# A change to a kernel

A Trainium2 kernel in raw Bass. Each change is traced through the code before it is run; then its result is given, and at the end why.

## The inputs

The reference program's inputs, by name, type and shape:

~~~text
x: float32 [32, 128, 128]
ctx_768: float32 [32, 77, 96]
g_xattn: float32 [1]
g_ffn: float32 [1]
L0_xattn_norm_g: float32 [128]
L0_xattn_norm_b: float32 [128]
L0_xattn_tnorm_g: float32 [96]
L0_xattn_tnorm_b: float32 [96]
L0_xattn_Wq: float32 [128, 128]
L0_xattn_bq: float32 [128]
L0_xattn_Wk: float32 [96, 128]
L0_xattn_bk: float32 [128]
L0_xattn_Wv: float32 [96, 128]
L0_xattn_bv: float32 [128]
L0_ffn_w_router: float32 [128, 8]
L0_ffn_w1: float32 [8, 128, 128]
L0_ffn_w2: float32 [8, 128, 128]
~~~

## The kernel

This version passes the check below. Parts that the changes do not touch are left out, as marked.

~~~python
from contextlib import ExitStack
import concourse.bass as bass
from concourse import mybir
ALU = mybir.AluOpType
ACT = mybir.ActivationFunctionType
AX = mybir.AxisListType
F32 = mybir.dt.float32
F32R = mybir.dt.float32r
U32 = mybir.dt.uint32
G = 4
CH = 4
SPLITS = 2
SLOTS = 4
EPS = 1e-5
def landed(s, par, dmas=1):
    return dmas * (8 * (s - par) + 16)
def at(steps, n, name):
    return len(steps) * n + steps.index(name) + 1
AB_USES = [
    (-1, "turn2"), (0, "s1c2"), (-1, "route2"), (0, "s1d2"), (0, "mT2"), (0, "s1a3"), (0, "s1b3"),
    (-1, "turn3"), (0, "s1c3"), (-1, "route3"), (0, "s1d3"), (1, "v"), (0, "mT3"),
    (1, "s1a0"), (1, "s1b0"),
# ... lines 23 to 27 left out
AB_SHIFT = {name: -shift for shift, name in AB_USES}
def ab_order(step, tiles):
    return [name for shift, name in AB_USES
            if 0 <= step + shift < tiles and (name, step + shift) not in (("q", 0), ("q", 1))]
STATS = ["ctx_stats", "x_stats", "ctx_moments", "x_moments"]
NORM = ["ctx_normed", "x_normed"]
NORM_P = ["cvar_eps", "crstd", "var_eps", "rstd"]
MAXP = ["hi", "lo"]
POST = ["recip", "scaled", "x1", "stats", "moments", "normed"]
LATE = ["top", "x_lo"]
POST_P = ["var_eps", "rstd"]
GATE = ["diff", "index", "den", "idx_f", "eq1", "eq2", "second", "both", "gates"]
def flamingo_kernel(nc, x, ctx, g_xattn, g_ffn, norm_g, norm_b, tnorm_g, tnorm_b,
                    Wq, bq, Wk, bk, Wv, bv, w_router, w1, w2, out):
    B, T, D = x.shape
    N, L = ctx.shape[1:]
    E = w_router.shape[1]
    H = 16
    HD = D // H
    S = B // G
    GT = G * T
    NP = N + 1
    J = CH
    QROWS = J * HD
    QR = 3 * QROWS
    Q_DMAS = 3
    K_HI_DMAS, K_LO_DMAS, K_SHARED = 2 * J, J, 2
    MR = QR + SPLITS * J
    NC = H // CH
    VC = 2 * HD
    VT = 2 * VC
    SCALE = float(HD) ** -0.5
    GATE_CUTS = (0, 2, 5, E)
    assert T == 128 and D == 128 and S % 2 == 0 and S >= 6 and E == 8
    x_v = x.rearrange("(s g) t d -> s t g d", g=G)
    ctx_v = ctx.rearrange("(s g) n l -> s n g l", g=G)
    out_v = out.rearrange("(s g) t d -> s t g d", g=G)
    gates_dram = nc.dram_tensor("gates_scratch", [2, E, G, T], F32, kind="Internal").ap()
    with ExitStack() as stack:
        def sb(name, shape, dt=F32):
            return stack.enter_context(nc.sbuf_tensor(name, shape, dt))
        def sem(name):
            return stack.enter_context(nc.semaphore(name))
        def sems(name, n):
            return [sem(f"{name}{i}") for i in range(n)]
# ... lines 73 to 89 left out
        CONSTS, ONES, WEIGHTS = 11, 3, 3
        HW_WEIGHTS = 18
        NG, NB_, BQ, BK, TG, TB, GX, GF, BQS = range(9)
        def col(i, n=128):
            return vec[0:n, i:i + 1]
# ... lines 95 to 116 left out
        LR = NC + 1
# ... lines 118 to 142 left out
        def ps(name):
            return stack.enter_context(nc.psum_tensor(name, [128, 512], F32))
# ... lines 145 to 178 left out
        def apart(eng):
            eng.sem_inc(held_apart, 1)
        def ab(s, name):
            step = s + AB_SHIFT[name]
            k = sum(len(ab_order(t, S)) for t in range(-2, step)) + ab_order(step, S).index(name)
            return k % 2, k // 2 + 1
        def steps(step):
            for i in range(-2, S + 2):
                step(i, i % 2)
        def ffn_units(i, j):
            return ((i - 2, 0, (i - 2, 3), (None, 4, 5)), (i - 2, 0, (i - 2, 5), (None, 6, 7)),
                    (i - 1, 1, (i - 2, 7), (None, 0, 1)), (i - 1, 1, (i - 1, 1), (None, 2, 3)))[j]
        def slots(i, par):
            def batch(t, b):
                t, d, b = t + b // G, (b // G) % 2, b % G
                return (t, par ^ d, b) if exists(t) else None
            for j in range(SLOTS):
                near = {k: batch(i, j + k) for k in range(-3, 4)}
                nxt = (i + 1, 1 - par) if exists(i + 1) else None
                third = (i + 2, par) if exists(i + 2) else None
                sf, d, (sp, ep), experts = ffn_units(i, j)
                held = (sp, sp % 2, ep) if exists(sp) else None
                ffn = (sf, par ^ d, held, experts if exists(sf) else (None,) * 3)
                yield j, near, nxt, third, ffn
        def exists(t):
            return 0 <= t < S
# ... lines 205 to 211 left out
        def k_hi_landed(s, par):
            return landed(s, par, K_HI_DMAS) - 16 * K_SHARED
        def k_lo_landed(s, par):
            return landed(s, par, K_LO_DMAS) + 16 * K_SHARED
        def q_landed(s, par):
            return landed(s - 2, par, Q_DMAS)
        q_banks = [bank_h[0], bank_h[1], bank_y, bank_c]
        def last(t):
            return t == S - 1
        def spread(t):
            return exists(t) and not last(t)
        weigh_banks = [bank_c, bank_s2[0], bank_s2[1], bank_y]
        @block.sync
        def _(sp):
            def load(s, par):
                sp.dma_start(ctx_sb[:, par], ctx_v[s]).then_inc(first_in[par], 16)
                sp.dma_start(x_sb[:, par], x_v[s]).then_inc(first_in[par], 16)
# ... lines 229 to 254 left out
            def max_rows(s, par, j):
                bank, n = ab(s, f"mT{j}")
                sp.wait_ge(ab_taken[bank], n)
                sp.dma_start(qs[QR:MR, par, :, T * j:T * j + T].bitcast(F32),
                             mT[:, j % 2, :].bitcast(F32)).then_inc(m_in[j], 16)
            def spread_gates(s, par):
                sp.wait_ge(gates_copied, s + 1)
                sp.dma_start(gates_dram[par].rearrange("e b t -> (e b) t"), gatesT[:, :]).then_inc(g_stored[par], 16)
# ... lines 263 to 291 left out
            def step(i, par):
                for j, near, nxt, third, ffn in slots(i, par):
                    if near[2]:
                        max_rows(*near[2])
                    if j == 1 and spread(i - 1):
                        spread_gates(i - 1, 1 - par)
                        broadcast_gates(i - 1, 1 - par, 0)
                    if j == 2 and spread(i - 1):
                        broadcast_gates(i - 1, 1 - par, 1)
                        broadcast_gates(i - 1, 1 - par, 2)
# ... lines 302 to 317 left out
        def _(pe):
            def claim(s, name, free=False):
                bank, n = ab(s, name)
                if n > 1 and not free:
                    pe.wait_ge(ab_taken[bank], n - 1)
                return bank_ab[bank], ab_ready[bank]
            def transpose_ctx(s):
                pe.wait_ge(norm_d, at(NORM, s, "ctx_normed"))
                p, ready = claim(s, "ctxT")
                for b in range(G):
                    mm = nc.tensor.transpose(p[0:L, N * b:N * b + N], cn[:, b, :], ident[0:N, 0:N])
                mm.then_inc(ready, 1)
            def transpose_x(s):
                pe.wait_ge(norm_d, at(NORM, s, "x_normed"))
                p, ready = claim(s, "xT")
                for b in range(G):
                    mm = nc.tensor.transpose(p[:, T * b:T * b + T], xn[:, b, :], ident[:, :])
                mm.then_inc(ready, 1)
# ... lines 336 to 349 left out
            def keep_on(bank, n):
                for _ in range(n):
                    nc.tensor.matmul(bank[:, 0:2 * T].rearrange("p (o t) -> p o t", o=2), ident[:, :],
                                     ident[:, :].rearrange("p (o t) -> p o t", o=1).broadcast_to([128, 2, T]),
                                     start=True, stop=True)
# ... lines 355 to 379 left out
            def stacked(s, par):
                pe.wait_ge(k_stacked[par], k_hi_landed(s, par))
                pe.wait_ge(k_lo_stacked[par], k_lo_landed(s, par))
                if s >= 2:
                    pe.wait_ge(q_stacked[par], q_landed(s, par))
            def scores(s, par, j, c):
                if j == 0 and c == 0:
                    stacked(s, par)
                if j == 0 and s < 2:
                    pe.wait_ge(q_rows_made, NC * s + c + 1)
                p, ready = claim(s, f"s1{'abcd'[c]}{j}")
                nc.tensor.matmul(p[:, 0:J * NP].rearrange("t (i n) -> t i n", n=NP), qs[0:QR, par, c, T * j:T * j + T],
                                 ks[0:QR, par, c, :, NP * j:NP * j + NP], start=True, stop=True).then_inc(ready, 1)
            def max_turn(s, par, j):
                pe.wait_ge(max_d, at(MAXP, G * s + j, "lo"))
                p, ready = claim(s, f"mT{j}", True)
                nc.tensor.transpose(p[0:SPLITS * H, 0:T],
                                    m_parts[:, :, :, :].rearrange("t i a c -> t (i a c)").bitcast(F32),
                                    ident[:, :]).then_inc(ready, 1)
            def scoresT(s, par, j, c):
                if s < 2 and (j, c) == (0, 0):
                    pe.wait_ge(ones_in[par], 16 * J)
                if c == 0:
                    pe.wait_ge(m_in[j], 16 * s + 16)
                m = NC * (G * s + j) + c
                if m >= 2:
                    pe.wait_ge(p_done, m - 1)
                p = bank_s2[c % 2]
                for i in range(J):
                    mm = nc.tensor.matmul(p[0:N, T * i:T * i + T], ks[:, par, c, i, NP * j:NP * j + N],
                                          qs[:, par, c, T * j:T * j + T], start=True, stop=True)
                mm.then_inc(s2_ready, 1)
# ... lines 412 to 433 left out
            def turn_heads(s, par, j):
                n = G * s + j
                pe.wait_ge(o_taken, n + 1)
                for r in range(2, 4):
                    mm = nc.tensor.transpose(bank_c[:, T * r:T * r + T], oT[:, T * r - 2 * T:T * r - T], ident[:, :])
                mm.then_inc(o_turned, 1)
            def turn(s, par, j):
                pe.wait_ge(post_d, at(POST, G * s + j, "normed"))
                p, ready = claim(s, f"turn{j}", j != 1 and not last(s))
                nc.tensor.transpose(p[:, 0:T], xn2[:, :], ident[:, :]).then_inc(ready, 1)
            def route(s, par, j):
# ... lines 445 to 449 left out
                nc.tensor.matmul(p[:, 0:E], xT32[:, j % 2, :], wr[:, :], start=True, stop=True).then_inc(ready, 1)
            def gates_turn(s):
                pe.wait_ge(gate_d, at(GATE, s, "gates"))
                nc.tensor.transpose(bank_h[0][0:G * E, 0:T], gates[:, :, :].rearrange("t e b -> t (e b)"),
                                    ident[:, :]).then_inc(gates_turned, 1)
            def hidden(s, par, e):
                if (s, e) == (0, 0):
                    pe.wait_ge(experts_made, 3)
                if e == 0 and last(s):
                    pe.wait_ge(late_d, at(LATE, G * s + G - 1, "x_lo"))
                if e == 0 and not last(s):
                    pe.wait_ge(gates_copied, s + 1)
                p = bank_h[e % 2]
# ... lines 463 to 487 left out
            def closing(j, near, ffn):
                sf, pf, held, e = ffn
                if near[-1]:
                    turn(*near[-2])
                    for c in range(NC):
                        values(*near[-1], c)
                if e[1] is not None:
                    hidden(sf, pf, e[1])
                if held:
                    (output_alone if last(held[0]) else output)(*held)
                if near[-2] and not near[-1]:
                    turn(*near[-2])
                if near[-1]:
                    route(*near[-2])
                    turn_heads(*near[-1])
                if e[2] is not None:
                    hidden(sf, pf, e[2])
                if near[-2] and not near[-1]:
                    route(*near[-2])
                if e[1] is not None:
                    (output_alone if last(sf) else output)(sf, pf, e[1])
            def step(i, par):
                for j, near, nxt, third, ffn in slots(i, par):
                    sf, pf, held, e = ffn
                    output_of = output_alone if last(sf) else output
                    if i >= S:
                        closing(j, near, ffn)
                        continue
                    if near[-2]:
                        turn(*near[-2])
                    if held:
                        (output_alone if last(held[0]) else output)(*held)
                    if near[2]:
                        scores(*near[2], 2)
                    if near[-1]:
                        for c in range(NC):
                            values(*near[-1], c)
                    if near[-2]:
                        route(*near[-2])
                    if near[2]:
                        scores(*near[2], 3)
                    if near[0]:
                        scoresT(*near[0], 1)
                    if near[-1]:
                        turn_heads(*near[-1])
                    if e[0] is not None:
                        hidden(sf, pf, e[0])
                    if j == 3 and third:
                        project_keys(third[0])
                    if e[1] is not None:
                        hidden(sf, pf, e[1])
                    if near[0]:
                        scoresT(*near[0], 2)
                    if j == 1 and nxt:
                        project_values(nxt[0])
                    if i == -1 and j >= 2:
                        keep_on(bank_s2[1], 2)
                    if i == 0 or (i == 1 and j < 2):
                        keep_on(bank_h[0], 2)
                    if near[2]:
                        max_turn(*near[2])
                    if j == 3 and third:
                        (project_queries if i >= 0 else project_query_rows)(third[0])
                    if e[2] is not None:
                        hidden(sf, pf, e[2])
                    if near[0]:
                        scoresT(*near[0], 3)
                    if e[0] is not None:
                        output_of(sf, pf, e[0])
                    if j == 2 and third:
                        transpose_ctx(third[0])
                    if near[3]:
                        scores(*near[3], 0)
                    if (i, j) == (-1, 3):
                        keep_on(bank_s2[1], 4)
                    if near[1]:
                        scoresT(*near[1], 0)
                    if e[1] is not None and j != 2:
                        output_of(sf, pf, e[1])
                    if near[3]:
                        scores(*near[3], 1)
                    if i == 0 or (i == 1 and j < 2):
                        keep_on(bank_h[1], 2 if i else 1)
                    if e[1] is not None and j == 2:
                        output_of(sf, pf, e[1])
                    if j == 2 and third:
                        transpose_x(third[0])
                    if j == 1 and spread(i - 1):
                        gates_turn(i - 1)
                    if i == -1 and j in (1, 2):
                        keep_on(bank_s2[1], 1)
            steps(step)
        @block.scalar
        def _(act):
            def evacuate_xT(s):
                bank, n = ab(s, "xT")
                act.wait_ge(ab_ready[bank], n)
                nc.scalar.activation(xnT[:, :], bank_ab[bank][:, :], ACT.Identity, bias=col(NB_),
                                     scale=col(NG)).then_inc(ab_taken[bank], 1)
            def evacuate_ctxT(s):
                bank, n = ab(s, "ctxT")
                act.wait_ge(ab_ready[bank], n)
                nc.scalar.activation(cnT[0:L, :], bank_ab[bank][0:L, 0:G * N], ACT.Identity, bias=col(TB, L),
                                     scale=col(TG, L)).then_inc(ab_taken[bank], 1)
            def max_store(s, par, j):
                bank, k = ab(s, f"mT{j}")
                act.wait_ge(ab_ready[bank], k)
                nc.scalar.activation(mT[:, j % 2, :], bank_ab[bank][0:SPLITS * H, 0:T],
                                     ACT.Copy).then_inc(ab_taken[bank], 1)
            def gate_rows(s):
                act.wait_ge(gates_turned, s + 1)
                nc.scalar.activation(gatesT[:, :], bank_h[0][0:G * E, 0:T], ACT.Copy).then_inc(gates_copied, 1)
            def evacuate_k(s, par):
                bank, n = ab(s, "k")
                act.wait_ge(ab_ready[bank], n)
                if s > 0:
                    act.wait_ge(k_stacked[1 - par], k_hi_landed(s - 1, 1 - par))
                    if s <= 2:
                        act.wait_ge(k_lo_stacked[1 - par], k_lo_landed(s - 1, 1 - par))
                else:
                    act.wait_ge(padded, 1)
                nc.scalar.activation(k_hi[:, :, 0:N], bank_ab[bank][:, 0:G * N].rearrange("p (b n) -> p b n", n=N),
                                     ACT.Identity, bias=col(BK)).then_inc(hi_k, 1)
            def evacuate_q(s, par):
                bank, n = ab(s, "q")
                act.wait_ge(ab_ready[bank], n)
                if s > 2:
                    act.wait_ge(q_stacked[1 - par], q_landed(s - 1, 1 - par))
                nc.scalar.activation(q_hi[:, :], bank_ab[bank][:, :], ACT.Identity,
                                     bias=col(BQS)).then_inc(hi_q, 1)
            def split_query_rows(s, par):
                if s == 0:
                    act.wait_ge(bias_turned, 1)
                    nc.scalar.activation(bq_rows[:, :], bank_s2[0][0:QR, 0:NC], ACT.Copy).then_inc(bias_in, 1)
                    act.wait_ge(bias_in, 1)
                for c in range(NC):
                    act.wait_ge(q_rows, NC * s + c + 1)
                    nc.scalar.activation(qs[0:QR, par, c, :], q_banks[c][0:QR, :], ACT.Identity,
                                         bias=bq_rows[:, c:c + 1]).then_inc(q_rows_hi, 1)
            def evacuate_v(s, par):
                bank, n = ab(s, "v")
                if s >= 2:
                    act.wait_ge(pv_done, NC * G * (s - 1))
                else:
                    act.wait_ge(v_ones[par], ONES)
                act.wait_ge(ab_ready[bank], n)
                for odd, done in enumerate((v_done, ab_taken[bank])):
                    k = VC * odd
# ... lines 636 to 638 left out
            def evacuate_heads(s, par, j):
                act.wait_ge(pv_done, NC * (G * s + j) + NC)
                nc.scalar.activation(oT[:, :], bank_c[:, 0:2 * T], ACT.Copy).then_inc(o_taken, 1)
            def evacuate_turned(s, par, j):
                bank, n = ab(s, f"turn{j}")
                act.wait_ge(ab_ready[bank], n)
                nc.scalar.activation(xT32[:, j % 2, :], bank_ab[bank][:, 0:T], ACT.Copy).then_inc(xT_done, 1)
                nc.scalar.activation(x_hi[:, par, T * j:T * j + T], bank_ab[bank][:, 0:T],
                                     ACT.Copy).then_inc(ab_taken[bank], 1)
            def exponent(s, par, j, c):
                m = NC * (G * s + j) + c
                act.wait_ge(s2_ready, m + 1)
                src = bank_s2[c % 2][0:N, :]
                nc.scalar.activation(p32[:, m % LR, :], src, ACT.Exp).then_inc(p_done, 1)
            def square(s, e):
                n = E * s + e
                act.wait_ge(u_done, n + 1)
                nc.scalar.activation(hs[:, e % 2, :], u[:, e % 2, :], ACT.Square).then_inc(hs_done, 1)
            def relu_square(s, e):
                n = E * s + e
                act.wait_ge(h_ready, n + 1)
                act.wait_ge(hs_done, n - 1)
                nc.scalar.activation(u[:, e % 2, :], bank_h[e % 2][:, :], ACT.Relu).then_inc(relu_done, 1)
                act.wait_ge(relu_done, e + 1)
                nc.scalar.activation(hs[:, e % 2, :], u[:, e % 2, :], ACT.Square).then_inc(hs_done, 1)
            def prepare_experts():
                act.wait_ge(experts_in, 16 * 3)
                nc.scalar.activation(w1_hi[:, :, :], w1_in[:, :, :], ACT.Copy).then_inc(experts_made, 1)
                act.wait_ge(tanh_done, 1)
                nc.scalar.activation(w2s[:, :, :], w2s[:, :, :], ACT.Copy, scale=col(GF)).then_inc(experts_made, 1)
            def gate_exp(s):
                act.wait_ge(gate_d, at(GATE, s, "diff"))
                nc.scalar.activation(gt[:, 1, :], gt[:, 0, :], ACT.Exp).then_inc(gate_e, 1)
                nc.scalar.activation(gt[:, 2, :], gt[:, 0, :], ACT.Exp, scale=0.5).then_inc(gate_e, 1)
            for dst, src in ((col(GX), g_xattn.rearrange("(n o) -> n o", o=1).broadcast_to([128, 1])),
                             (col(GF), g_ffn.rearrange("(n o) -> n o", o=1).broadcast_to([128, 1])),
                             (col(NG), norm_g.rearrange("(n o) -> n o", o=1)),
                             (col(NB_), norm_b.rearrange("(n o) -> n o", o=1)),
                             *((vec[QROWS * i:QROWS * i + QROWS, BQ:BQ + 1],
                                bq[QROWS * i:QROWS * i + QROWS].rearrange("(g d o) -> d g o", d=HD, o=1))
                               for i in range(J)),
                             (wv[0:L, :], Wv), (wv[L:L + 1, :], bv.rearrange("(o n) -> o n", o=1))):
                with nc.allow_non_contiguous_dma(reason="short vectors"):
                    act.dma_start(dst, src).then_inc(w_in, 16)
            act.wait_ge(w_in, 16 * HW_WEIGHTS)
            nc.scalar.activation(vec[:, GX:GX + 2], vec[:, GX:GX + 2], ACT.Tanh).then_inc(tanh_done, 1)
            act.wait_ge(tanh_done, 1)
            def step(i, par):
                for j, near, nxt, third, ffn in slots(i, par):
                    sf, pf, held, e = ffn
                    squared = relu_square if last(sf) else square
                    if near[-1]:
                        evacuate_heads(*near[-1])
                    if near[0]:
                        exponent(*near[0], 1)
                    if j == 1 and exists(i - 1):
                        gate_exp(i - 1)
                    if j == 3 and third:
                        evacuate_k(*third)
                    if j == 1 and nxt:
                        evacuate_v(*nxt)
                    if e[0] is not None:
                        squared(sf, e[0])
                    if near[2]:
                        max_store(*near[2])
                    if (i, j) == (-1, 2):
                        prepare_experts()
                    if near[0]:
                        exponent(*near[0], 2)
                    if e[1] is not None:
                        squared(sf, e[1])
                    if j == 3 and third:
                        (evacuate_q if i >= 0 else split_query_rows)(*third)
                    if j == 2 and third:
                        evacuate_ctxT(third[0])
                    if near[0]:
                        exponent(*near[0], 3)
                    if e[2] is not None:
                        squared(sf, e[2])
                    if j == 2 and third:
                        evacuate_xT(third[0])
                    if j == 1 and near[1]:
                        exponent(*near[1], 0)
                    if j == 1 and spread(i - 1):
                        gate_rows(i - 1)
                    if near[-1]:
                        evacuate_turned(*near[-1])
                    if j != 1 and near[1]:
                        exponent(*near[1], 0)
            steps(step)
        @block.vector
        def _(dve):
            def stats(s, par):
                if s >= 2:
                    dve.wait_ge(ctx_in[par], landed(s - 2, par))
                else:
                    dve.wait_ge(first_in[par], 32)
                for b in range(G):
                    ins = nc.vector.bn_stats(c_st[:, b, :], ctx_sb[:, par, b, :])
                ins.then_inc(stats_d, 1)
                yield
                if s >= 2:
                    dve.wait_ge(x_in[par], landed(s - 2, par))
                for b in range(G):
                    ins = nc.vector.bn_stats(x_st[:, b, :], x_sb[:, par, b, :])
                ins.then_inc(stats_d, 1)
                yield
                dve.wait_ge(stats_d, at(STATS, s, "x_stats"))
                apart(dve)
                for b in range(G):
                    ins = nc.vector.bn_aggr(c_mv[:, b, :], c_st[:, b, :])
                ins.then_inc(stats_d, 1)
                for b in range(G):
                    ins = nc.vector.bn_aggr(x_mv[:, b, :], x_st[:, b, :])
                ins.then_inc(stats_d, 1)
                yield
            def normalise_ctx(s, par):
                dve.wait_ge(norm_p, at(NORM_P, s, "crstd"))
                for b in range(G):
                    ins = nc.vector.tensor_scalar(cn[:, b, :], ctx_sb[:, par, b, :], c_mv[:, b, 0:1],
                                                  nrm[0:N, 1, b:b + 1], ALU.subtract, ALU.mult)
                    if b == G - 1:
                        ins.then_inc(norm_d, 1)
                    if b % 2:
                        yield
            def normalise_x(s, par):
                dve.wait_ge(norm_p, at(NORM_P, s, "rstd"))
                for b in range(G):
                    ins = nc.vector.tensor_scalar(xn[:, b, :], x_sb[:, par, b, :], x_mv[:, b, 0:1],
                                                  nrm[:, 3, b:b + 1], ALU.subtract, ALU.mult)
                    if b == G - 1:
                        ins.then_inc(norm_d, 1)
                    if b % 2:
                        yield
            def low_keys(s, par):
                bank, n = ab(s, "k")
                dve.wait_ge(hi_k, s + 1)
                if s > 0:
                    dve.wait_ge(k_lo_stacked[1 - par], k_lo_landed(s - 1, 1 - par))
                nc.vector.scalar_tensor_tensor(out=k_lo[:, :, 0:N],
                                               in0=bank_ab[bank][:, 0:G * N].rearrange("p (b n) -> p b n", n=N),
                                               scalar=col(BK), in1=k_hi[:, :, 0:N].bitcast(F32), op0=ALU.add,
                                               op1=ALU.subtract).then_inc(ab_taken[bank], 1)
                yield
# ... lines 783 to 814 left out
            def attended(s, par, j):
                n = G * s + j
                view = bank_c[:, 2 * T:4 * T].rearrange("t (h v) -> t h v", v=VC)
                dve.wait_ge(o_turned, n + 1)
                nc.vector.reciprocal(rden[:, :].rearrange("t (h o) -> t h o", o=1),
                                     view[:, :, HD:HD + 1]).then_inc(post_d, 1)
                yield
                dve.wait_ge(post_d, at(POST, n, "recip"))
                nc.vector.tensor_tensor(o[:, :].rearrange("t (h d) -> t h d", d=HD), view[:, :, 0:HD],
                                        rden[:, :].rearrange("t (h o) -> t h o", o=1).broadcast_to([T, H, HD]),
                                        ALU.mult).then_inc(post_d, 1)
                yield
                if j == 0:
                    dve.wait_ge(res_in[par], landed(s, par))
                    if s >= 3:
                        dve.wait_ge(y_added, s - 2)
                dve.wait_ge(post_d, at(POST, n, "scaled"))
                nc.vector.tensor_tensor(x1[:, s % 3, j, :].rearrange("t (i r e) -> t i r e", i=J, r=2),
                                        x_res[:, par, j, :].rearrange("t (i r e) -> t i r e", i=J, r=2),
                                        o[:, :].rearrange("t (r i e) -> t i r e", i=J, r=2), ALU.add).then_inc(post_d, 1)
                yield
                dve.wait_ge(post_d, at(POST, n, "x1"))
                nc.vector.bn_stats(st2[:, :], x1[:, s % 3, j, :]).then_inc(post_d, 1)
                yield
                dve.wait_ge(post_d, at(POST, n, "stats"))
                apart(dve)
                nc.vector.bn_aggr(mv2[:, :], st2[:, :]).then_inc(post_d, 1)
                yield
            def normalise2(s, par, j):
                n = G * s + j
                dve.wait_ge(post_p, at(POST_P, n, "rstd"))
                nc.vector.tensor_scalar(xn2[:, :], x1[:, s % 3, j, :], mv2[:, 0:1], rs2[:, 1:2], ALU.subtract,
                                        ALU.mult).then_inc(post_d, 1)
            def low_x(s, par, j):
                bank, k = ab(s, f"turn{j}")
                dve.wait_ge(ab_taken[bank], k)
                nc.vector.tensor_tensor(x_lo[:, par, T * j:T * j + T], xT32[:, j % 2, :],
                                        x_hi[:, par, T * j:T * j + T].bitcast(F32), ALU.subtract).then_inc(late_d, 1)
# ... lines 853 to 859 left out
            def gate(s):
                bank, k = ab(s, "route3")
                dve.wait_ge(ab_taken[bank], k)
                dve.wait_ge(late_d, at(LATE, G * s + G - 1, "top"))
                apart(dve)
                nc.vector.tensor_tensor(gt[:, 0, :], top[:, :, 1], top[:, :, 0], ALU.subtract).then_inc(gate_d, 1)
                for b in range(G):
                    ins = nc.vector.max_index(index[:, b, :], top[:, b, :], logits[:, b, :])
                ins.then_inc(gate_d, 1)
                yield
                dve.wait_ge(gate_e, 2 * s + 1)
                nc.vector.tensor_scalar(gt[:, 3, :], gt[:, 1, :], 1.0, None, ALU.add).then_inc(gate_d, 1)
                yield
                if last(s):
                    dve.wait_ge(gate_d, at(GATE, s, "den"))
                    nc.vector.reciprocal(gt[:, 4, :], gt[:, 3, :]).then_inc(den_inverted, 1)
                dve.wait_ge(gate_d, at(GATE, s, "index"))
                nc.vector.tensor_copy(idx_f[:, :, :], index[:, :, 0:2]).then_inc(gate_d, 1)
                yield
                dve.wait_ge(gate_d, at(GATE, s, "idx_f"))
                for which, dst in ((0, eq1), (1, eq2)):
                    nc.vector.tensor_tensor(dst[:, :, :], iota[:, :, :],
                                            idx_f[:, :, which:which + 1].broadcast_to([T, G, E]),
                                            ALU.is_equal).then_inc(gate_d, 1)
                yield
                dve.wait_ge(gate_e, 2 * s + 2)
                dve.wait_ge(gate_d, at(GATE, s, "eq2"))
                nc.vector.tensor_tensor(eq2[:, :, :], eq2[:, :, :],
                                        gt[:, 1 if last(s) else 2, :].rearrange("t (b o) -> t b o", o=1)
                                        .broadcast_to([T, G, E]),
                                        ALU.mult).then_inc(gate_d, 1)
                yield
                dve.wait_ge(gate_d, at(GATE, s, "second"))
                nc.vector.tensor_tensor(eq1[:, :, :], eq1[:, :, :], eq2[:, :, :], ALU.add).then_inc(gate_d, 1)
                yield
                if last(s):
                    dve.wait_ge(den_inverted, 1)
                else:
                    dve.wait_ge(gate_p, s + 1)
                dve.wait_ge(gate_d, at(GATE, s, "both"))
                nc.vector.tensor_tensor(gates[:, :, :].rearrange("t e b -> t b e"), eq1[:, :, :],
                                        gt[:, 4, :].rearrange("t (b o) -> t b o", o=1).broadcast_to([T, G, E]),
                                        ALU.mult).then_inc(gate_d, 1)
                yield
            def gated(s, par, e):
                n = E * s + e
                if e in GATE_CUTS:
                    dve.wait_ge(g_in[par][GATE_CUTS.index(e)], landed(s, par))
                dve.wait_ge(h_ready, n + 1)
                nc.vector.scalar_tensor_tensor(out=u[:, e % 2, :], in0=bank_h[e % 2][:, :], scalar=0.0,
                                               in1=gb[:, par, e, :], op0=ALU.max, op1=ALU.mult).then_inc(u_done, 1)
            def weighed(s, par, e):
                p = weigh_banks[e % len(weigh_banks)]
                dve.wait_ge(y_done, E * s + e + 1)
                if e == 0:
                    dve.wait_ge(gate_d, at(GATE, s, "gates"))
                    dve.wait_ge(stored[par], landed(s - 2, par))
                else:
                    dve.wait_ge(y_weighed, e)
                for b in range(G):
                    ins = nc.vector.scalar_tensor_tensor(out=y_out[:, par, b, :], in0=p[:, D * b:D * b + D],
                                                         scalar=gates[:, e, b:b + 1],
                                                         in1=x1[:, s % 3, b, :] if e == 0 else y_out[:, par, b, :],
                                                         op0=ALU.mult, op1=ALU.add)
                    if e == E - 1 and b % 2:
                        ins.then_inc(last_weighed, 1)
                if e < E - 1:
                    ins.then_inc(y_weighed, 1)
            def finish(s, par):
                dve.wait_ge(y_done, E * s + E)
                if s >= 2:
                    dve.wait_ge(stored[par], landed(s - 2, par))
                nc.vector.tensor_tensor(y_out[:, par].rearrange("t b d -> t (b d)"),
                                        x1[:, s % 3].rearrange("t b d -> t (b d)"), bank_y[:, :],
                                        ALU.add).then_inc(y_added, 1)
            def chained(*stages):
                for stage in stages:
                    yield from stage
            tops = {}
            def tops_of(batch):
                if batch not in tops:
                    tops[batch] = maximum(*batch)
                return tops[batch]
            def take(stage, count=1):
                for _ in range(count):
                    next(stage, None)
            nc.vector.memset(ones[:, :], 1.0).then_inc(ones_made, 1)
            nc.vector.memset(cnT[L:L + 1, :], 1.0).then_inc(ones_made, 1)
            clear_values(dve, nc.vector, 0)
            nc.vector.memset(k_hi[:, :, N:NP].bitcast(F32), 0.0).then_inc(padded, 1)
            nc.vector.memset(k_lo[:, :, N:NP].bitcast(F32), 0.0).then_inc(padded, 1)
            take(stats(0, 0), 3)
            take(normalise_ctx(0, 0), 3)
            dve.wait_ge(w_in, 16 * HW_WEIGHTS)
            nc.vector.tensor_copy(wk[:, :].rearrange("c (i d g) -> c i d g", i=J, d=HD),
                                  wk_in[:, :].rearrange("c (i g d) -> c i d g", i=J, d=HD)).then_inc(w_made, 1)
            take(normalise_x(0, 0), 3)
            for term in range(3):
                r = QROWS * term
                nc.vector.tensor_scalar(wq_rows[:, :, r:r + QROWS].rearrange("c g (i d) -> c g i d", i=J),
                                        wq_in[:, :].rearrange("c (i g d) -> c g i d", i=J, d=HD), SCALE, None,
                                        ALU.mult).then_inc(w_made, 1)
            nc.vector.tensor_scalar(col(BQS), col(BQ), SCALE, None, ALU.mult).then_inc(w_made, 1)
            nc.vector.tensor_scalar(wq[:, :].rearrange("c (i d g) -> c i d g", i=J, d=HD),
                                    wq_in[:, :].rearrange("c (i g d) -> c i d g", i=J, d=HD), SCALE, None,
                                    ALU.mult).then_inc(w_made, 1)
            dve.wait_ge(const_made, CONSTS)
            def step(i, par):
                for j, near, nxt, third, ffn in slots(i, par):
                    sf, pf, held, e = ffn
                    gated_or_weighed = weighed if last(sf) else gated
                    none = iter(())
                    top_scores = tops_of(near[2]) if near[2] else none
                    post = attended(*near[-1]) if near[-1] else none
                    gates_now = j == 1 and exists(i - 1)
                    gating = gate(i - 1) if gates_now else none
                    prepare = none
                    if j == 0 and third and i >= 0:
                        prepare = stats(*third)
                    if j == 2 and third and i >= -1:
                        prepare = chained(normalise_ctx(*third), normalise_x(*third))
                    if j == 3 and third:
                        prepare = chained(low_keys(*third), (low_queries if i >= 0 else low_query_rows)(*third))
                    if (i, j) == (-2, 3):
                        take(prepare)
                        nc.vector.memset(ks[:, 1, 0:2].bitcast(F32), 0.0).then_inc(zeroed[1], 1)
                        moments = stats(1, 1)
                        for _ in range(3):
                            take(prepare)
                            take(moments)
                        take(prepare, 9)
                    take(top_scores)
                    take(top_scores)
                    take(top_scores)
                    if held and last(held[0]):
                        weighed(*held)
                    if i >= S and near[-2] and not near[-1]:
                        gated(sf, pf, e[1])
                    if near[-2]:
                        routed(*near[-2])
                    take(top_scores)
                    take(post)
                    take(top_scores)
                    take(post)
                    take(top_scores)
                    if near[-2]:
                        low_x(*near[-2])
                    take(gating)
                    take(gating)
                    take(top_scores)
                    if j == 2 and exists(i - 2) and not last(i - 2):
                        finish(i - 2, par)
                    take(gating)
                    take(post)
                    take(top_scores)
                    take(post)
                    take(gating)
                    take(gating)
                    take(prepare, 2 if j == 2 else 1)
                    take(post)
                    if e[1] is not None and not (i >= S and near[-2] and not near[-1]):
                        gated_or_weighed(sf, pf, e[1])
                    take(prepare, 2 if j == 2 else 1)
                    if i >= S and near[-1]:
                        normalise2(*near[-1])
                    if e[2] is not None and not last(sf):
                        gated(sf, pf, e[2])
                    take(prepare)
                    take(prepare)
                    take(gating)
                    take(gating)
                    take(prepare)
                    take(gating)
                    take(prepare)
                    if near[3]:
                        take(tops_of(near[3]))
                    if near[-1] and i < S:
                        normalise2(*near[-1])
                    take(prepare, 9)
            steps(step)
        @block.gpsimd
        def _(pool):
            def norm_rstd(s, which):
                pool.wait_ge(stats_d, at(STATS, s, f"{which}_moments"))
                apart(pool)
                n, mv, k, scale, eps, names = {"ctx": (N, c_mv, 0, 1.0, EPS, ("cvar_eps", "crstd")),
                                               "x": (T, x_mv, 2, 1.0 + EPS, EPS * EPS, ("var_eps", "rstd"))}[which]
                nc.gpsimd.tensor_scalar(nrm[0:n, k, :], mv[:, :, 1], scale, eps, ALU.mult, ALU.add).then_inc(norm_p, 1)
                pool.wait_ge(norm_p, at(NORM_P, s, names[0]))
                nc.gpsimd.tensor_tensor(nrm[0:n, k + 1, :], nrm[0:n, k, :], neg_half[0:n, :],
                                        ALU.pow).then_inc(norm_p, 1)
            def rstd(s, par, j):
                n = G * s + j
                pool.wait_ge(post_d, at(POST, n, "moments"))
                apart(pool)
                nc.gpsimd.tensor_scalar(rs2[:, 0:1], mv2[:, 1:2], EPS, None, ALU.add).then_inc(post_p, 1)
                pool.wait_ge(post_p, at(POST_P, n, "var_eps"))
                nc.gpsimd.tensor_tensor(rs2[:, 1:2], rs2[:, 0:1], neg_half[:, 0:1], ALU.pow).then_inc(post_p, 1)
            def gate_roots(s):
                pool.wait_ge(gate_d, at(GATE, s, "den"))
                nc.gpsimd.tensor_tensor(gt[:, 4, :], gt[:, 3, :], neg_half[:, :], ALU.pow).then_inc(gate_p, 1)
            def load(s, par):
                pool.wait_ge(norm_d, at(NORM, s - 2, "x_normed"))
                apart(pool)
                pool.dma_start(ctx_sb[:, par], ctx_v[s]).then_inc(ctx_in[par], 16)
                pool.dma_start(x_sb[:, par], x_v[s]).then_inc(x_in[par], 16)
            def load_rows(s, par):
                if s >= 2:
                    pool.wait_ge(post_d, at(POST, G * (s - 2) + G - 1, "x1"))
                    apart(pool)
                pool.dma_start(x_res[:, par], x_v[s]).then_inc(res_in[par], 16)
            def stack_low_k(s, par):
                if s >= 2:
                    pool.wait_ge(s2_ready, NC * G * (s - 1))
                    apart(pool)
                if s < 2:
                    pool.wait_ge(zeroed[par], 2)
                bank, n = ab(s, "k")
                pool.wait_ge(ab_taken[bank], n)
                apart(pool)
                for i in range(J):
                    r = QROWS + HD * i
                    pool.dma_start(ks[r:r + HD, par, :, i, :].bitcast(F32),
                                   k_lo[QROWS * i:QROWS * i + QROWS].rearrange("p b n -> p (b n)").bitcast(F32))\
                        .then_inc(k_lo_stacked[par], 16)
                for i in range(K_SHARED if s < 2 else 0):
                    r = 2 * QROWS + HD * i
                    pool.dma_start(ks[r:r + HD, par, :, i, :].bitcast(F32),
                                   k_hi[QROWS * i:QROWS * i + QROWS].rearrange("p b n -> p (b n)").bitcast(F32))\
                        .then_inc(k_lo_stacked[par], 16)
            def low_experts():
                pool.wait_ge(experts_made, 1)
                nc.gpsimd.tensor_tensor(w1_lo[:, :, :], w1_in[:, :, :], w1_hi[:, :, :].bitcast(F32),
                                        ALU.subtract).then_inc(experts_made, 1)
            def store(s, par):
                pool.wait_ge(y_added, s + 1)
                apart(pool)
                pool.dma_start(out_v[s], y_out[:, par]).then_inc(stored[par], 16)
            nc.gpsimd.memset(ident[:, :], 0.0).then_inc(const_made, 1)
            pool.wait_ge(const_made, 1)
            nc.gpsimd.affine_select(out=ident[:, :], in_=ident[:, :], compare_op=ALU.not_equal, fill=1.0, base=0,
                                    pattern=[[-1, 128]], channel_multiplier=1).then_inc(const_made, 1)
            nc.gpsimd.memset(neg_half[:, :], -0.5).then_inc(const_made, 1)
            for e in range(E):
                nc.gpsimd.memset(iota[:, :, e], float(e)).then_inc(const_made, 1)
            nc.gpsimd.memset(ks[:, 0, 0:2].bitcast(F32), 0.0).then_inc(zeroed[0], 1)
            nc.gpsimd.memset(ks[:, 0, 2:4].bitcast(F32), 0.0).then_inc(zeroed[0], 1)
            def step(i, par):
                for j, near, nxt, third, ffn in slots(i, par):
                    if (i, j) == (-1, 0):
                        nc.gpsimd.memset(ks[:, 1, 2:4].bitcast(F32), 0.0).then_inc(zeroed[1], 1)
                    if j == (0 if i == -1 else 2) and third:
                        norm_rstd(third[0], "ctx")
                        norm_rstd(third[0], "x")
                    if (i, j) == (-1, 0):
                        clear_values(pool, nc.gpsimd, 1)
                    if j == 1 and spread(i - 1):
                        gate_roots(i - 1)
                    if j == (2 if i == -1 else 0) and nxt:
                        load_rows(*nxt)
                    if (i, j) == (0, 0):
                        low_experts()
                    if near[-1]:
                        rstd(*near[-1])
                    if j == 3 and third:
                        stack_low_k(*third)
                    if j == (3 if i == -1 else 1) and i > -2 and exists(i + 3):
                        load(i + 3, 1 - par)
                    if j == 2 and exists(i - 2) and not last(i - 2):
                        store(i - 2, par)
            steps(step)
_INS = ["x", "ctx_768", "g_xattn", "g_ffn", "L0_xattn_norm_g", "L0_xattn_norm_b", "L0_xattn_tnorm_g",
        "L0_xattn_tnorm_b", "L0_xattn_Wq", "L0_xattn_bq", "L0_xattn_Wk", "L0_xattn_bk", "L0_xattn_Wv",
        "L0_xattn_bv", "L0_ffn_w_router", "L0_ffn_w1", "L0_ffn_w2"]
def kernel(**inputs):
    import numpy as _np
    import concourse.bacc as _bacc
    from concourse import mybir as _mybir
    from concourse.bass_utils import run_bass_kernel_spmd as _run
    nc = _bacc.Bacc("TRN2", target_bir_lowering=False, num_devices=1)
    arrays, args = {}, []
    for name in _INS:
        a = _np.ascontiguousarray(inputs[name])
        arrays[f"in_{name}_dram"] = a
        args.append(nc.dram_tensor(f"in_{name}_dram", a.shape, _mybir.dt.from_np(a.dtype), kind="ExternalInput").ap())
    args.append(nc.dram_tensor("out_0_dram", tuple(inputs["x"].shape), _mybir.dt.float32, kind="ExternalOutput").ap())
    flamingo_kernel(nc, *args)
    r = _run(nc, [arrays], core_ids=[0])
    return r.results[0]["out_0_dram"]
~~~

## The check

Each version is built for the chip and then run in the instruction-level simulator with its race detector on. The run must end, and the outputs must be finite and agree with the reference within bounds. A version can fail by a data race, a semaphore race, a deadlock, NaN or inf, wrong values, a read of memory that it has not written, or a refusal by the build. The simulator fills memory that was never written with NaN and refuses most reads of bytes that still belong to an earlier tile.

## Change 1, to the kernel above

~~~diff
--- before.py
+++ after.py
@@ -546,6 +546,8 @@
                         keep_on(bank_h[0], 2)
                     if near[2]:
                         max_turn(*near[2])
+                    if j == 2 and third:
+                        transpose_ctx(third[0])
                     if j == 3 and third:
                         (project_queries if i >= 0 else project_query_rows)(third[0])
                     if e[2] is not None:
@@ -554,26 +556,24 @@
                         scoresT(*near[0], 3)
                     if e[0] is not None:
                         output_of(sf, pf, e[0])
-                    if j == 2 and third:
-                        transpose_ctx(third[0])
                     if near[3]:
                         scores(*near[3], 0)
                     if (i, j) == (-1, 3):
                         keep_on(bank_s2[1], 4)
                     if near[1]:
                         scoresT(*near[1], 0)
+                    if j == 1 and spread(i - 1):
+                        gates_turn(i - 1)
                     if e[1] is not None and j != 2:
                         output_of(sf, pf, e[1])
                     if near[3]:
                         scores(*near[3], 1)
                     if i == 0 or (i == 1 and j < 2):
                         keep_on(bank_h[1], 2 if i else 1)
+                    if j == 2 and third:
+                        transpose_x(third[0])
                     if e[1] is not None and j == 2:
                         output_of(sf, pf, e[1])
-                    if j == 2 and third:
-                        transpose_x(third[0])
-                    if j == 1 and spread(i - 1):
-                        gates_turn(i - 1)
                     if i == -1 and j in (1, 2):
                         keep_on(bank_s2[1], 1)
             steps(step)
@@ -705,22 +705,24 @@
                         prepare_experts()
                     if near[0]:
                         exponent(*near[0], 2)
-                    if e[1] is not None:
+                    if j == 2 and third:
+                        evacuate_ctxT(third[0])
+                    if e[1] is not None and j != 2:
                         squared(sf, e[1])
                     if j == 3 and third:
                         (evacuate_q if i >= 0 else split_query_rows)(*third)
-                    if j == 2 and third:
-                        evacuate_ctxT(third[0])
                     if near[0]:
                         exponent(*near[0], 3)
+                    if j == 1 and spread(i - 1):
+                        gate_rows(i - 1)
+                    if e[1] is not None and j == 2:
+                        squared(sf, e[1])
                     if e[2] is not None:
                         squared(sf, e[2])
                     if j == 2 and third:
                         evacuate_xT(third[0])
                     if j == 1 and near[1]:
                         exponent(*near[1], 0)
-                    if j == 1 and spread(i - 1):
-                        gate_rows(i - 1)
                     if near[-1]:
                         evacuate_turned(*near[-1])
                     if j != 1 and near[1]:
@@ -973,11 +975,14 @@
                     post = attended(*near[-1]) if near[-1] else none
                     gates_now = j == 1 and exists(i - 1)
                     gating = gate(i - 1) if gates_now else none
-                    prepare = none
+                    prepare, ahead = none, none
                     if j == 0 and third and i >= 0:
                         prepare = stats(*third)
+                        ahead = prepare if i > 0 else none
+                    if j == 1 and third and i >= -1:
+                        ahead = normalise_ctx(*third)
                     if j == 2 and third and i >= -1:
-                        prepare = chained(normalise_ctx(*third), normalise_x(*third))
+                        ahead = normalise_x(*third)
                     if j == 3 and third:
                         prepare = chained(low_keys(*third), (low_queries if i >= 0 else low_query_rows)(*third))
                     if (i, j) == (-2, 3):
@@ -989,7 +994,9 @@
                             take(moments)
                         take(prepare, 9)
                     take(top_scores)
+                    take(ahead)
                     take(top_scores)
+                    take(ahead)
                     take(top_scores)
                     if held and last(held[0]):
                         weighed(*held)
@@ -1004,32 +1011,26 @@
                     take(top_scores)
                     if near[-2]:
                         low_x(*near[-2])
-                    take(gating)
-                    take(gating)
-                    take(top_scores)
+                    take(gating, 3)
+                    if j in (2, 3):
+                        take(post)
+                        take(post)
                     if j == 2 and exists(i - 2) and not last(i - 2):
                         finish(i - 2, par)
-                    take(gating)
-                    take(post)
-                    take(top_scores)
-                    take(post)
-                    take(gating)
-                    take(gating)
-                    take(prepare, 2 if j == 2 else 1)
-                    take(post)
+                    if j == 2:
+                        take(post)
+                    if j == 3:
+                        take(prepare)
+                        take(post)
                     if e[1] is not None and not (i >= S and near[-2] and not near[-1]):
                         gated_or_weighed(sf, pf, e[1])
-                    take(prepare, 2 if j == 2 else 1)
+                    take(gating, 4)
+                    take(post, 3)
+                    take(prepare)
                     if i >= S and near[-1]:
                         normalise2(*near[-1])
                     if e[2] is not None and not last(sf):
                         gated(sf, pf, e[2])
-                    take(prepare)
-                    take(prepare)
-                    take(gating)
-                    take(gating)
-                    take(prepare)
-                    take(gating)
                     take(prepare)
                     if near[3]:
                         take(tops_of(near[3]))
@@ -1108,7 +1109,7 @@
                 for j, near, nxt, third, ffn in slots(i, par):
                     if (i, j) == (-1, 0):
                         nc.gpsimd.memset(ks[:, 1, 2:4].bitcast(F32), 0.0).then_inc(zeroed[1], 1)
-                    if j == (0 if i == -1 else 2) and third:
+                    if (i, j) == (-1, 0) and third:
                         norm_rstd(third[0], "ctx")
                         norm_rstd(third[0], "x")
                     if (i, j) == (-1, 0):
@@ -1121,6 +1122,9 @@
                         low_experts()
                     if near[-1]:
                         rstd(*near[-1])
+                    if j == 0 and i >= 0 and third:
+                        norm_rstd(third[0], "ctx")
+                        norm_rstd(third[0], "x")
                     if j == 3 and third:
                         stack_low_k(*third)
                     if j == (3 if i == -1 else 1) and i > -2 and exists(i + 3):
~~~

### Trace

1. The hunks, in order.
 - PE: `transpose_ctx` moves up, right after `max_turn` (cn, a bank_ab bank). `gates_turn` moves ahead of `output_of` and `scores(*near[3], 1)` (bank_h[0]). `transpose_x` goes ahead of `output_of` in slot 2.
 - ACT: `evacuate_ctxT` moves before `squared(e[1])`. In slot 2 that square follows exponent 3. `gate_rows` moves before `squared(e[2])`.
 - DVE: a new generator `ahead` carries `stats` (slot 0, i > 0), `normalise_ctx` (slot 1) and `normalise_x` (slot 2). The takes of `top_scores`, `gating`, `post` and `prepare` are redistributed.
 - Pool: the `norm_rstd` call under `j == (0 if i == -1 else 2) and third` now sits under `(i, j) == (-1, 0) and third`. A second call is added after `rstd` under `j == 0 and i >= 0 and third`. These touch nrm, norm_p and stats_d.

2. Bank order on PE. Does any move change the sequence of AB claims? In slot 2 the claims run turn, scores 2, route, scores 3, `max_turn`, ctxT, s1a, s1b, xT, both before and after. Only `hidden` and `output` calls, which use other banks, are crossed. The lines of AB_USES for slot 2 are left out, but the relative call order is the same, so the numbers from `ab` still match.

3. `gates_turn` into bank_h[0]. In slot 1, `ffn_units` gives experts (None, 6, 7), so `gated(6)` reads bank_h[0]. The wait is `pe.wait_ge(gate_d, at(GATE, s, "gates"))`. `gate` yields seven times. DVE does `take(gating, 3)`, then `gated(6)`, then `take(gating, 4)`, so the "gates" increment follows `gated(6)` on DVE's strict FIFO. The next `hidden` of expert 0 waits `gates_copied`. At i = 1, j = 1 `keep_on(bank_h[0], 2)` comes earlier on PE, and no later `keep_on` uses that bank. This access is ordered.

4. Could ACT's earlier `gate_rows` form a cycle? PE must first pass `scoresT(*near[1], 0)`, which needs `p_done` up to exponent 2 of near[0]. ACT issues that exponent earlier. `gate_exp` and `evacuate_v` are earlier too. `output_of` for expert 6 needs the square of 6, also ahead of `gate_rows`. No cycle.

5. `transpose_x` before `output_of` in slot 2. The claim needs an earlier bank use to be taken, by DVE's reduces. DVE gets there after `gated(0)` and `gated(1)`, which need only `hidden(0)` and `hidden(1)`, both already issued. With i < S, sf is never the last batch, so no `weighed` waits on that output. This closes.

6. DVE take counts. `attended` has five yields: slot 1 takes 2 + 3, slot 2 takes 2 + 2 + 1, slot 3 takes 2 + 2 + 1. `stats` has three: two by `ahead`, the third by `take(prepare)`. At i = 0 it is all by `prepare`, drained by the closing `take(prepare, 9)`. `normalise_ctx` and `normalise_x` have two yields each, and both `ahead` takes use them up. `top_scores` goes from nine takes to seven including the one for near[3]. `maximum` is left out, so its yield count cannot be checked. `low_query_rows` is left out as well.

7. Is cn overwritten early by `normalise_ctx(i + 2)` in slot 1? The previous reader is `transpose_ctx(i + 1)` at step i − 1, slot 2. DVE then ran `low_keys(i + 1)`, which waits `hi_k`. ACT raises that only after `project_keys`, a PE instruction behind the transpose. The Trainium skill's TensorE page says matmuls complete in program order. So cn is free. nrm is single too: its rewrite for s waits the moments of s, which DVE issues after `normalise_x(s - 1)`.

8. Who now produces norm_p for each batch? Loop by hand, with `third = (i + 2, par)`:
 - i = −2: third = (0, 0). Old code: the condition is `j == 2`, so slot 2 ran `norm_rstd(0, "ctx")` and `norm_rstd(0, "x")`, four increments.
 - i = −2, new code: `(i, j) == (-1, 0)` is false in all four slots, and `i >= 0` is false. No call for s = 0.
 - i = −1: third = (1, 1), slot 0 calls it for s = 1.
 - i = 0: third = (2, 0), called in slot 0. i = S − 3: third = (S − 1, ·), called. From i = S − 2 on, third is None.
 Batch 0 has no call left.

9. Does Pool's preamble cover batch 0? It is printed in full: the ident memset, `affine_select`, the neg_half memset, eight iota memsets, two ks memsets, then `def step`. There is no `norm_rstd`. The only lines raising norm_p are the two `.then_inc(norm_p, 1)` inside `norm_rstd`, and no marker of omission falls in the Pool program.

10. Who waits on it? DVE's preamble runs `take(stats(0, 0), 3)`, bringing stats_d to 4, and then `take(normalise_ctx(0, 0), 3)`, whose first line is `dve.wait_ge(norm_p, at(NORM_P, s, "crstd"))`. With four names, s = 0 and index 1, the value is 2. norm_p stands at 0.

11. Could Pool reach `norm_rstd(1)` and raise norm_p to 2 by accident? Before step −1, Pool meets (−2, 3) with `stack_low_k(0, 0)`. It waits `zeroed[0]` ≥ 2, which its own memsets supply. It then waits `ab_taken[bank]` for use "k" of batch 0, raised by DVE's `low_keys(0)`, behind the stuck wait. Even past that, `norm_rstd(1, "ctx")` would wait stats_d ≥ 4 + 3 = 7, while stats_d stays at 4 because `stats(1, 1)` is issued at DVE's (−2, 3). So DVE waits on Pool and Pool waits on DVE. PE stands at `transpose_ctx(0)` waiting norm_d ≥ 1, which never comes.

12. Weighing. The rearranged banks, takes and squares close on the printed lines, apart from the yields of `maximum` and `low_query_rows`, which are not visible. The lost `norm_rstd` call for batch 0 is certain on every schedule and is met before any output. The forecast is a deadlock in the prologue: DVE at norm_p ≥ 2, PE at norm_d ≥ 1, Pool at `stack_low_k`'s `ab_taken` wait.

Verdict before the run: it deadlocks (chance of passing: 2 in 100).

### Result

The version deadlocked.

~~~text
DeadlockException: Deadlock detected!
simulate(): machine quiescent with 35 timeline(s) still parked — deadlock:
  core 0 I-2961: parked on SemWait { wait: SyncWait { sync_type: semaphore, id: 114, ant_name: Some("ab_ready0"), wait_mode: sem_ge_imm, wait_value: Some(1), wait_reg: None }, receive_overhead_ns: 8 }
  core 0 I-308: parked on SemWait { wait: SyncWait { sync_type: semaphore, id: 119, ant_name: Some("norm_d"), wait_mode: sem_ge_imm, wait_value: Some(1), wait_reg: None }, receive_overhead_ns: 29 }
  core 0 I-3790: parked on SemWait { wait: SyncWait { sync_type: semaphore, id: 120, ant_name: Some("norm_p"), wait_mode: sem_ge_imm, wait_value: Some(2), wait_reg: None }, receive_overhead_ns: 7 }
[cut]
~~~

## Trying a fix

Steps 8 to 11 already found it. The message parks one timeline on `norm_p` >= 2, the "crstd" wait of `normalise_ctx(0, 0)`, and another on `norm_d` >= 1, that of `transpose_ctx(0)`. The rest is cut. Batch 0 needs its two `norm_rstd` calls back, in slot 2 of step -2.

~~~diff
--- before.py
+++ after.py
@@ -1110,5 +1110,5 @@
                     if (i, j) == (-1, 0):
                         nc.gpsimd.memset(ks[:, 1, 2:4].bitcast(F32), 0.0).then_inc(zeroed[1], 1)
-                    if (i, j) == (-1, 0) and third:
+                    if (i, j) in ((-2, 2), (-1, 0)) and third:
                         norm_rstd(third[0], "ctx")
                         norm_rstd(third[0], "x")
~~~

At (-2, 2) `third` is (0, 0), so Pool raises `norm_p` to 4 once the DVE preamble has brought `stats_d` to 4. Batch 1 keeps slot 0 of step -1, and later batches the new call after `rstd`, so each batch is served once, in order. The remaining risk is what the deadlock hid: the redistributed takes, above all seven takes of the left-out `maximum`, and the earlier transposes. The printed waits close, so a pass is likely. Chance of passing: 88 in 100.

The patched version passed the check.

The patch cures the fault, as the run confirms: batch 0 gets its two calls back, and no wait is added beyond those inside `norm_rstd`, which the version before the change also had for batch 0. It leaves the rest of change 1 in place; the patched version was not run on a chip. The try's "in slot 2 of step -2" is too narrow as a need: at this place in the code any slot of that step comes before Pool's blocking wait in `stack_low_k(0, 0)`, slot 3 included, because the call stands above it. The try's "The rest is cut" passes over a third printed wait, `ab_ready0` >= 1. No hunk was tested alone.

## Why change 1 failed

A wait whose increments are never issued cannot end. The rule comes from the code and the message. Before the change, the condition `j == (0 if i == -1 else 2) and third` protected batch 0, because its `else 2` also covered i = -2. A chip would hang too, by the code; not run.

The trace in hindsight. The forecast was right, by the true cause, which steps 8 to 11 hold. Step 2 is false in saying that only `hidden` and `output` calls are crossed: `transpose_ctx` also crosses `scoresT(*near[0], 3)`, which writes bank_s2 and claims no AB bank, so the claim order stands. Step 5 is false in saying `gated(0)` and `gated(1)` "need only `hidden(0)` and `hidden(1)`": for e = 0, which is in `GATE_CUTS`, `gated` also waits on `g_in[par][0]`. The result settles the norm_p and norm_d waits; the Pool wait is in no printed line of the message. Step 6 left the yields of `maximum` and `low_query_rows` open, and step 7 leans on `project_keys`, whose body is left out. The pass of the patched version shows that the remaining moves hold together in the simulator.

To carry over. When a call in a software-pipelined loop is moved and its condition is split by step index, list for every batch, the prologue steps included, which branch now makes the call, and compare its increments with the first wait on them.
